# Node stage: last tiles' normalisation run one step earlier, last residual add moved to the Vector engine, and padding rows of the x1 table stored separately

A Trainium2 kernel in raw Bass, reviewed for correctness before it was run.

## The reference

~~~python
import numpy as np
import jax
import jax.numpy as jnp
def _softmax(x, axis=-1):
    return jax.nn.softmax(x, axis=axis)
def _gelu(x):
    return jax.nn.gelu(x, approximate=True)
def _silu(x):
    return jax.nn.silu(x)
def _sigmoid(x):
    return jax.nn.sigmoid(x)
def _layernorm(x, axis=-1, eps=1e-05):
    m = jnp.mean(x, axis=axis, keepdims=True)
    v = jnp.var(x, axis=axis, keepdims=True)
    return (x - m) / jnp.sqrt(v + eps)
def _scatter_add(tgt, idx, src, axis=0):
    return tgt.at[idx].add(src)
def _segment_sum(src, seg, n):
    return jax.ops.segment_sum(src, seg, n)
kernel_name = 'mk_gnn_resnorm_d2_gnn_r32_c5f608'
def setup_inputs(seed: int=0):
    np.random.seed(seed)
    _w = jnp.asarray
    def _rec_inputs():
        import jax
        import jax.numpy as jnp
        _gk = jax.random.key(seed)
        x = -0.0002117 + 1 * jax.random.normal(jax.random.fold_in(_gk, 1), (10000, 512), jnp.float32)
        src = jax.random.randint(jax.random.fold_in(_gk, 2), (5000,), 0, 10000, jnp.int32)
        dst = jnp.minimum((10000 * jax.random.uniform(jax.random.fold_in(_gk, 3), (5000,)) ** 2.0).astype(jnp.int32), 9999)
        _o = jnp.argsort(dst, stable=True)
        src = src[_o]
        dst = dst[_o]
        edge_attr_512 = -8.16379e-05 + 0.999858 * jax.random.normal(jax.random.fold_in(_gk, 12), (5000, 512), jnp.float32)
        return (x, src, dst, edge_attr_512)
    x, src, dst, edge_attr_512 = _rec_inputs()
    def _L0_gnn_setup():
        import jax, jax.numpy as jnp
        import numpy as np
        N_NODES = 50000
        EMBED_DIM = 512
        N_EDGES = 25000
        NEG_SLOPE = 0.01
        key = jax.random.key(seed)
        k1, k2, k3 = jax.random.split(key, 3)
        X = jax.random.normal(k1, (N_NODES, EMBED_DIM), dtype=jnp.float32)
        W = jax.random.normal(k2, (EMBED_DIM, EMBED_DIM), dtype=jnp.float32) / np.sqrt(EMBED_DIM)
        b = jnp.zeros((EMBED_DIM,), dtype=jnp.float32)
        edge_index = jax.random.randint(k3, (2, N_EDGES), 0, N_NODES, dtype=jnp.int32)
        return {'X': X, 'W': W, 'b': b, 'edge_index': edge_index}
    _L0_gnn_all = _L0_gnn_setup()
    _L0_gnn_in = {k: v for k, v in _L0_gnn_all.items() if k in ('W', 'b')}
    del _L0_gnn_all
    def _L1_gnn_setup():
        import jax, jax.numpy as jnp
        import numpy as np
        N = 50000
        E = 6250
        IN = 512
        H = 8
        D = 64
        EPS = 1e-05
        def _xavier(k, out_f, in_f):
            std = float(np.sqrt(2.0 / (in_f + out_f)))
            return jax.random.normal(k, (out_f, in_f), dtype=jnp.float32) * std
        key = jax.random.key(seed)
        ks = jax.random.split(key, 10)
        z = jnp.zeros((H * D,), jnp.float32)
        return {'node_feat': jax.random.normal(ks[0], (N, IN), dtype=jnp.float32), 'edge_feat': jax.random.normal(ks[1], (E, IN), dtype=jnp.float32), 'src': jax.random.randint(ks[2], (E,), 0, N), 'dst': jax.random.randint(ks[3], (E,), 0, N), 'Wq': _xavier(ks[4], H * D, IN), 'bq': z, 'Wr': _xavier(ks[5], H * D, 3 * IN), 'br': z, 'Wk': _xavier(ks[6], H * D, H * D), 'bk': z, 'Wv': _xavier(ks[7], H * D, H * D), 'bv': z, 'Wo': _xavier(ks[8], H * D, H * D), 'bo': z, 'gamma': jnp.ones((IN,), jnp.float32), 'beta': jnp.zeros((IN,), jnp.float32)}
    _L1_gnn_all = _L1_gnn_setup()
    _L1_gnn_in = {k: v for k, v in _L1_gnn_all.items() if k in ('Wq', 'bq', 'Wr', 'br', 'Wk', 'bk', 'Wv', 'bv', 'Wo', 'bo', 'gamma', 'beta')}
    del _L1_gnn_all
    return {'x': x, 'src': src, 'dst': dst, 'edge_attr_512': edge_attr_512, 'L0_gnn_W': _L0_gnn_in['W'], 'L0_gnn_b': _L0_gnn_in['b'], 'L1_gnn_Wq': _L1_gnn_in['Wq'], 'L1_gnn_bq': _L1_gnn_in['bq'], 'L1_gnn_Wr': _L1_gnn_in['Wr'], 'L1_gnn_br': _L1_gnn_in['br'], 'L1_gnn_Wk': _L1_gnn_in['Wk'], 'L1_gnn_bk': _L1_gnn_in['bk'], 'L1_gnn_Wv': _L1_gnn_in['Wv'], 'L1_gnn_bv': _L1_gnn_in['bv'], 'L1_gnn_Wo': _L1_gnn_in['Wo'], 'L1_gnn_bo': _L1_gnn_in['bo'], 'L1_gnn_gamma': _L1_gnn_in['gamma'], 'L1_gnn_beta': _L1_gnn_in['beta']}
def reference(x, src, dst, edge_attr_512, L0_gnn_W, L0_gnn_b, L1_gnn_Wq, L1_gnn_bq, L1_gnn_Wr, L1_gnn_br, L1_gnn_Wk, L1_gnn_bk, L1_gnn_Wv, L1_gnn_bv, L1_gnn_Wo, L1_gnn_bo, L1_gnn_gamma, L1_gnn_beta):
    import jax
    import jax.numpy as jnp
    def _L0_gnn_ref(X, W, b, edge_index):
        import jax, jax.numpy as jnp
        import numpy as np
        N_NODES = 50000
        EMBED_DIM = 512
        N_EDGES = 25000
        NEG_SLOPE = 0.01
        N = X.shape[0]
        loop = jnp.arange(N, dtype=edge_index.dtype)
        src = jnp.concatenate([edge_index[0], loop])
        dst = jnp.concatenate([edge_index[1], loop])
        deg = jax.ops.segment_sum(jnp.ones_like(dst, dtype=X.dtype), dst, num_segments=N)
        dinv = jnp.where(deg > 0, jax.lax.rsqrt(deg), 0.0)
        norm = dinv[src] * dinv[dst]
        H = X @ W
        msgs = H[src] * norm[:, None]
        out = jax.ops.segment_sum(msgs, dst, num_segments=N) + b
        return jnp.where(out >= 0, out, NEG_SLOPE * out)
    def _L1_gnn_ref(node_feat, edge_feat, src, dst, Wq, bq, Wr, br, Wk, bk, Wv, bv, Wo, bo, gamma, beta):
        import jax, jax.numpy as jnp
        import numpy as np
        N = 50000
        E = 6250
        IN = 512
        H = 8
        D = 64
        EPS = 1e-05
        def _xavier(k, out_f, in_f):
            std = float(np.sqrt(2.0 / (in_f + out_f)))
            return jax.random.normal(k, (out_f, in_f), dtype=jnp.float32) * std
        n = node_feat.shape[0]
        e = edge_feat.shape[0]
        scaler = 1.0 / np.sqrt(D)
        x_cat = jnp.concatenate([node_feat[src], node_feat[dst], edge_feat], axis=-1)
        r = x_cat @ Wr.T + br
        q = (node_feat @ Wq.T + bq).reshape(n, H, D)
        k = (r @ Wk.T + bk).reshape(e, H, D)
        v = (r @ Wv.T + bv).reshape(e, H, D)
        a = jnp.einsum('ehd,ehd->eh', q[dst], k) * scaler
        amax = jax.ops.segment_max(a, dst, num_segments=n)
        ae = jnp.exp(a - amax[dst])
        asum = jax.ops.segment_sum(ae, dst, num_segments=n)
        attn = ae / asum[dst]
        m = v * attn[..., None]
        out = jax.ops.segment_sum(m, dst, num_segments=n).reshape(n, H * D)
        out = out @ Wo.T + bo
        out = node_feat + out
        mean = out.mean(axis=0)
        var = jnp.mean(jnp.square(out - mean), axis=0)
        out = (out - mean) * jax.lax.rsqrt(var + EPS) * gamma + beta
        return out
    edge_index = jnp.stack([src, dst])
    x = _layernorm(x + _L0_gnn_ref(x, L0_gnn_W, L0_gnn_b, edge_index), axis=-1)
    x = _layernorm(x + _L1_gnn_ref(x, edge_attr_512, src, dst, L1_gnn_Wq, L1_gnn_bq, L1_gnn_Wr, L1_gnn_br, L1_gnn_Wk, L1_gnn_bk, L1_gnn_Wv, L1_gnn_bv, L1_gnn_Wo, L1_gnn_bo, L1_gnn_gamma, L1_gnn_beta), axis=-1)
    return x
_drawn_inputs = setup_inputs
def setup_inputs(seed=0):
    import zlib
    import numpy as np
    out = dict(_drawn_inputs(seed))
    spreads = {'L0_gnn_b': (0.0, 0.1),
     'L1_gnn_bq': (0.0, 0.8),
     'L1_gnn_br': (0.0, 0.415),
     'L1_gnn_bk': (0.0, 0.8),
     'L1_gnn_bv': (0.0, 0.412),
     'L1_gnn_bo': (0.0, 0.8),
     'L1_gnn_gamma': (1.0, 0.2),
     'L1_gnn_beta': (0.0, 0.1)}
    factors = {}
    for name, (base, spread) in spreads.items():
        noise = np.random.default_rng([zlib.crc32(name.encode()), seed]).standard_normal(out[name].shape)
        drawn = base * np.exp(spread * noise) if base else spread * noise
        out[name] = jnp.asarray(drawn.astype(out[name].dtype))
    for name, factor in factors.items():
        out[name] = (out[name] * factor).astype(out[name].dtype)
    return out
~~~

## The kernel before

This version passed the check below.

Parts that the change does not touch are left out, as marked.

~~~python
from contextlib import ExitStack
import concourse.bass as bass
from concourse import mybir
F32 = mybir.dt.float32
F32R = mybir.dt.float32r
BF16 = mybir.dt.bfloat16
I32 = mybir.dt.int32
ALU = mybir.AluOpType
ACT = mybir.ActivationFunctionType
AX = mybir.AxisListType
P = 128
N = 10000
E = 5000
D = 512
H = 8
K = D // P
NT = -(-N // P)
NP = NT * P
ET = -(-E // P)
EP = ET * P
BE = 2 * P
NB = EP // BE
LAST = N - (NT - 1) * P
BITS = 7
EPS = 1e-5
NEG_SLOPE = 0.01
START = -1e30
WR_EDGE, W0, WR_SRC, WR_DST, WQ, WK, WV, WO = range(8)
NW = 8
WH = K * D // 2
EARLY = 4
PIECE = 192
HOMES = 12
def wait(eng, sem, count):
    if isinstance(count, int) and count <= 0:
        return
    eng.wait_ge(sem, count)
def wait_alone(eng, sem, count, passed):
    eng.wait_ge(sem, count)
    eng.sem_inc(passed, 1)
def landed(j, s, k, ring):
    if isinstance(j, int):
        return 16 * ((j - k) // ring + 1)
    return (j - s) * (16 // ring) + 16 * ((s - k) // ring + 1)
def sweep(eng, n, lag, unroll, head, step, split=None, tail=True, plain=0):
    end = head + (n - plain - head) // unroll * unroll
    for j in range(head):
# ... lines 48 to 55 left out
def load_x1(nc, g, i):
    n = min(4, NT - 4 * i)
    to = g.x1_homes[i % HOMES][:, 0:n * D].rearrange("p (t d) -> p t d", t=n)
    nc.sync.dma_start(to, g.x1_table[4 * i * P:(4 * i + n) * P, :].rearrange("(t p) d -> p t d", p=P)).then_inc((g.node_in + g.x1_out)[i % HOMES], 16)
class Shared:
    pass
def gnn_kernel(nc, x, dst_in, src_in, eid_in, ea, weights, br, bv, rows, out):
# ... lines 63 to 65 left out
    def dram(name, shape, dt):
        return nc.dram_tensor(name, shape, dt, kind="Internal").ap()
# ... lines 68 to 77 left out
    with ExitStack() as whole:
        def sem(name, ctx=whole):
            return ctx.enter_context(nc.semaphore(name))
        def sb(ctx, name, shape, dt=F32):
            return ctx.enter_context(nc.sbuf_tensor(name, shape, dt))
        def banks(ctx, name, n=8):
            return [ctx.enter_context(nc.psum_tensor(f"{name}{i}", [P, 512], F32)) for i in range(n)]
        g.ps = banks(whole, "ps")
        g.passed = sem("wait_passed")
        g.const_in = sem("constants_loaded")
        g.step_v, g.steps = sem("vector_step"), [0]
# ... lines 89 to 145 left out
        def w(half, slot, k, lo=0, n=D):
            return half[:, slot, k * D + lo:k * D + lo + n]
        def product(pe, to, left, right, first, last, onto=False):
            pe.matmul(to, left[0], right[1], start=first, stop=False, skip_group_check=onto)
            pe.matmul(to, left[1], right[0], start=False, stop=False, skip_group_check=onto)
# ... lines 151 to 200 left out
def prologue_stage(nc, g):
    sb, sem = g.sb, g.sem
    R = 4
    RP = 4
    PRE = 11
    LATE = 4
    with ExitStack() as ctx:
# ... lines 208 to 228 left out
        WORSE, SUMMED, IN_PSUM, FLAG = 1, 2, 3, 4
# ... lines 230 to 233 left out
        FLOATS, COLUMNS, HOT, HISTOGRAM, CNT, ROOT, DINV = 1, 2, 4, 5, 6, 7, 8
        idx_ok, cum_ok = sem("gather_columns_ready"), sem("prefix_in_psum")
        start_ok, stored, goes_in, dinv_out = sem("start_ready"), sem("pads_stored"), sem("goes_loaded"), sem("dinv_stored")
        ONES, EPSILON, IDENTITY, TABLES, ZERO = 1, 2, 3, 6, 7
# ... lines 238 to 248 left out
        RUNS, ENDS, CARRIED, CARRY_TURNED, COUNTED, TURNED, DEGREES, ROOTS, DINV_DST = 2, 4, 5, 6, 7, 8, 9, 10, 11
# ... lines 250 to 261 left out
    def sync_program(sp):
# ... lines 263 to 287 left out
        sp.dma_start(g.bv_col[:], g.bv.rearrange("(k p) -> p k", p=P), allow_slow_non_contiguous=True).then_inc(const_in, 16)
        sp.dma_start(g.b_row[:], g.rows[0:1, :].to_broadcast([P, D])).then_inc(const_in, 16)
        sp.dma_start(g.bk_row[:], g.rows[2:3, :].to_broadcast([P, D])).then_inc(const_in, 16)
        sp.wait_ge(start_ok, 2)
# ... lines 292 to 357 left out
    def scalar_program(act):
        def weights_high(i):
            if i < 2:
                act.wait_ge(w_in[(0, 4)[i]], 16)
            else:
                act.wait_ge(w_in[i // 2], 32)
            nc.scalar.copy(g.w_half(g.w_hi, i), g.w_half(g.over_lo, i)).then_inc(w_hi_ok, 1)
# ... lines 365 to 451 left out
    def gpsimd_program(pool):
# ... lines 453 to 470 left out
        with pool.If(flag > 0):
            pool.wait_ge(copied, 48)
            nc.gpsimd.dma_start(ix.dst_row[:], g.dst_in[0:EP, :].rearrange("e c -> (e c)").unsqueeze(0).to_broadcast([P, EP])).then_inc(count_in, 16)
            for i, of in enumerate((g.dst_in, g.src_in, g.eid_in)):
                nc.gpsimd.dma_start(ix.cols[:, i, :], of[0:EP, :].rearrange("(t p) c -> p (t c)", p=P), allow_slow_non_contiguous=True).then_inc(count_in, 16)
            nc.gpsimd.iota(ix.place_row[:], [[1, EP]], base=0, channel_multiplier=0, allow_small_or_imprecise_dtypes=True).then_inc(counted, 1)
            pool.wait_ge(rank_ok, 1)
            with pool.Fori(0, ET) as t:
                nc.gpsimd.tensor_copy(ix.put[:, 0:3], ix.cols[:, :, bass.ds(t, 1)].rearrange("p c t -> p (c t)")).then_inc(put_ok, 1)
                nc.gpsimd.tensor_copy(ix.put[:, 3:4], ix.rank[:, bass.ds(t, 1)]).then_inc(put_ok, 1)
                wait_alone(pool, put_ok, 2 * t + 2, g.passed)
                for i, to in enumerate((g.sdst, g.ssrc, g.seid)):
                    nc.gpsimd.indirect_dma_start(out=to, out_offset=bass.IndirectOffsetOnAxis(ap=ix.put[:, 3:4], axis=0), in_=ix.put[:, i:i + 1], in_offset=None).then_inc(put_out, 16)
                pool.wait_ge(put_out, 48 * t + 48)
# ... lines 485 to 501 left out
    def tensor_program(pe):
# ... lines 503 to 507 left out
        def edge_part(t):
# ... lines 509 to 512 left out
            for k in range(K):
                if t == 0 and k == 2:
                    turn_tables()
                    pe.wait_ge(w_lo_ok, 2)
# ... lines 517 to 582 left out
    def vector_program(dve):
# ... lines 584 to 595 left out
        def scan(t):
# ... lines 597 to 599 left out
            for k in range(K):
                before = run[:, (t - 1) % R, k, P - 1:P] if t else 0.0
                v.tensor_tensor_scan(run[:, t % R, k, :], g.goes_on[:, t * P:(t + 1) * P], ps_x[t % 2][:, k * P:(k + 1) * P],
                                     before, ALU.mult, ALU.add).then_inc(scan_ok, 1)
# ... lines 604 to 611 left out
        with dve.If(flag > 0):
# ... lines 613 to 616 left out
            with dve.Fori(0, ET) as t:
                v.tensor_scalar(ix.one_row[:], ix.dst_row[:], ix.cols_f[:, 0, bass.ds(t, 1)], 0.0, ALU.is_lt, ALU.add,
                                accum_out=ix.less[:, 0, bass.ds(t, 1)]).then_inc(counted, 1)
                dve.wait_ge(counted, 3 * t + 3)
                v.tensor_scalar(ix.one_row[:], ix.dst_row[:], ix.cols_f[:, 0, bass.ds(t, 1)], None, ALU.is_equal).then_inc(counted, 1)
                dve.wait_ge(counted, 3 * t + 4)
                v.scalar_tensor_tensor(ix.one_row[:], ix.place_row[:], ix.cols_f[:, 2, bass.ds(t, 1)], ix.one_row[:], ALU.is_lt, ALU.mult,
                                       accum_out=ix.less[:, 1, bass.ds(t, 1)]).then_inc(counted, 1)
                dve.wait_ge(counted, 3 * t + 5)
            v.tensor_tensor(ix.rank[:], ix.less[:, 0, :], ix.less[:, 1, :], ALU.add).then_inc(rank_ok, 1)
# ... lines 627 to 670 left out
        dve.wait_ge(index_step, ROOT)
        then(v.reciprocal(y, small[:, 0, :]))
        then(v.tensor_tensor(t2, y, y, ALU.mult))
        then(v.tensor_tensor(t2, t2, degree, ALU.mult))
# ... lines 675 to 695 left out
        y, half = deg[:, 2, :], deg[:, 3, :]
        then(v.reciprocal(y, deg[:, 1, :]))
        then(v.tensor_tensor(half, y, y, ALU.mult))
        then(v.tensor_tensor(half, half, deg[:, 0, :], ALU.mult))
        then(v.tensor_scalar(half, half, -0.5, 1.5, ALU.mult, ALU.add))
        v.tensor_tensor(dinv_dst[:], y, half, ALU.mult).then_inc(deg_step, 1)
        low(10)
        low(11)
        for t in ahead(0):
            if t > 11:
                low(t)
        for j in range(NB + 1):
            next_one, next_two = first_and_second(j + 1)
            if j == NB:
                for t in ahead(j)[2:]:
                    low(t)
                continue
            scan(2 * j)
            for t in next_one:
                low(t)
            scan(2 * j + 1)
            for t in next_two:
                low(t)
            if j + 2 < EARLY:
                weights_low(j + 2)
    return sync_program, scalar_program, gpsimd_program, tensor_program, vector_program
def node_stage(nc, g):
    sb, sem = g.sb, g.sem
    with ExitStack() as ctx:
        RX = 8
        RS = 4
        RY = 4
        xr, rn = g.node_x, g.node_sum
        gr = sb(ctx, "node_agg", [P, 2, D])
        g_hi = sb(ctx, "agg_hi", [P, 2, K, P], F32R)
        g_lo = sb(ctx, "agg_lo", [P, 2, K, P], F32R)
        z = sb(ctx, "node_z", [P, 2, D])
        y = sb(ctx, "node_y", [P, RY, D])
        x1 = sb(ctx, "node_x1", [P, RY, D])
        stats = sb(ctx, "node_stats", [P, RY, 6])
        mv = sb(ctx, "node_mv", [P, RY, 4])
        root = sb(ctx, "node_root", [P, RY, 1])
        ps = g.ps
        ps_t, ps_o = ps[0:2], ps[4:8]
        later_in = g.later_in = sem("later_weights_in")
        FIRST_PIECE = 16
        AFTER_PIECES = FIRST_PIECE + (2 * NW - EARLY) * WH // PIECE
        def has_piece(j):
            return not isinstance(j, int) or FIRST_PIECE <= j < AFTER_PIECES
        def piece(half, j):
            return half[:].rearrange("p w n -> p (w n)")[:, bass.ds((j - FIRST_PIECE) * PIECE + EARLY * WH, PIECE)]
        b_in = g.const_in
        open_ok, seed_ok = sem("banks_written"), sem("node_bias_in_psum")
        g.open_ok = open_ok
        x_in, rn_in = g.node_in, g.sum_in
        agg_ok = sem("node_agg_ok")
        turned, hi_ok, lo_ok, mm_ok = (sem(n) for n in ("node_turned", "node_high", "node_low", "node_product"))
        z_ok, leaky_ok, y_ok, stat_ok, root_ok, scale_ok, x1_ok = (sem(n) for n in (
            "node_z_ok", "node_leaky", "node_y_ok", "node_stat", "node_root_ok", "node_scale", "x1_ok"))
        x1_out = g.x1_out = [sem(f"x1_out{s}") for s in range(RY)]
        def by_k(row):
            return row.rearrange("p (k e) -> p k e", k=K)
        def by_k(row):
            return row.rearrange("p (k e) -> p k e", k=K)
    def sync_program(sp):
        def load_later(i):
            at = i * 8 * PIECE + EARLY * WH
            sp.dma_start(g.over_lo[:].rearrange("p w n -> p (w n)")[:, bass.ds(at, 8 * PIECE)].rearrange("p (k n) -> p k n", k=8 * PIECE // D),
                         g.weights[bass.ds(i * (8 * PIECE // K) + EARLY * WH // K, 8 * PIECE // K), :].rearrange("(k p) n -> p k n", p=P)).then_inc(later_in, 16)
        def step(j, s, on):
            if isinstance(j, int) and j == 11:
                load_later(0)
            if s == 0 and not (isinstance(j, int) and (j < FIRST_PIECE or j + 8 >= AFTER_PIECES)):
                sp.wait_ge(later_in, (j - FIRST_PIECE) * 2 + 16)
                load_later((j - FIRST_PIECE) // 8 + 1)
            if on(0) and not (isinstance(j, int) and j < RX):
                wait(sp, y_ok, j - RX + 1)
                sp.dma_start(xr[:, s, :], g.x[bass.ds(j * P, P), :]).then_inc(x_in[s], 16)
            if on(10):
                q = (s - 10) % RY
                sp.wait_ge(x1_ok, j - 9)
                sp.dma_start(g.x1_table[bass.ds((j - 10) * P, P), :], x1[:, q, :]).then_inc(x1_out[q], 16)
        sweep(sp, NT, 10, 8, 16, step)
        sp.wait_ge(b_in, 64)
        for s in range(RY):
            sp.wait_ge(x1_out[s], 16 * ((NT - 1 - s) // RY + 1))
    def gpsimd_program(pool):
        for j in range(-2, NT + 6):
            i = j - 6
            if i >= 0:
                pool.wait_ge(leaky_ok, i + 1)
                pool.wait_ge(agg_ok, min(i + 5, NT))
                wait(pool, x1_ok, i - RY + 1)
                nc.gpsimd.tensor_tensor(y[:, i % RY, :], z[:, i % 2, :], xr[:, i % RX, :], ALU.add).then_inc(y_ok, 1)
            t = j + 2
            if RS <= t < NT:
                wait(pool, agg_ok, t - RS + 1)
                nc.gpsimd.indirect_dma_start(out=rn[:, t % RS, :], out_offset=None, in_=g.sum_table,
                                             in_offset=bass.IndirectOffsetOnAxis(ap=g.last_edge[:, t:t + 1], axis=0)).then_inc(rn_in[t % RS], 16)
        for acc in (g.acc_x, g.acc_xx, g.sum_y, g.sum_xx):
            nc.gpsimd.memset(acc[:], 0.0)
    def scalar_program(act):
        def step(j, s, on):
            if on(6):
                q = (s - 6) % 2
                if isinstance(j, int) and j == 6:
                    for out in g.part_out:
                        act.wait_ge(out, 16 * ET // len(g.part_out))
                act.wait_ge(mm_ok, j - 5)
                wait(act, y_ok, j - 7)
                nc.scalar.copy(z[:, q, :], ps_o[(s - 6) % 4][:]).then_inc(z_ok, 1)
            if on(4):
                h = s % 2
                act.wait_ge(turned, j - 3)
                wait(act, mm_ok, j - 5)
                nc.scalar.copy(g_hi[:, h, :, :], by_k(ps_t[h][:])).then_inc(hi_ok, 1)
            if has_piece(j):
                if s == 0:
                    act.wait_ge(later_in, (j - FIRST_PIECE) * 2 + 16)
                nc.scalar.copy(piece(g.w_hi, j), piece(g.over_lo, j)).then_inc(g.w_hi_ok, 1)
            if on(9):
                q = (s - 9) % RY
                act.wait_ge(stat_ok, 2 * (j - 9) + 2)
                nc.scalar.activation(root[:, q, :], mv[:, q, 1:2], ACT.Sqrt, bias=g.eps[:]).then_inc(root_ok, 1)
            if on(3):
                if isinstance(j, int) and j == 3:
                    act.wait_ge(b_in, 64)
                    act.wait_ge(open_ok, 4)
                wait(act, leaky_ok, j - 6)
                nc.scalar.copy(ps_o[(s - 3) % 4][:], g.b_row[:]).then_inc(seed_ok, 1)
            if on(10):
                q = (s - 10) % RY
                act.wait_ge(scale_ok, 2 * (j - 10) + 2)
                wait(act, x1_out[q], landed(j, s, 10 + RY, RY))
                nc.scalar.activation(x1[:, q, :], y[:, q, :], ACT.Identity, bias=mv[:, q, 3:4], scale=mv[:, q, 2:3]).then_inc(x1_ok, 1)
        sweep(act, NT, 10, 8, 16, step)
    def vector_program(dve):
        v = nc.vector
        def split_edge_bias():
            dve.wait_ge(g.part_mm, ET)
            dve.wait_ge(b_in, 64)
            br_wide = g.br_col[:].unsqueeze(2).to_broadcast([P, K, P])
            to_hi, to_lo = (by_k(h[:, WR_EDGE, 0:K * BE])[:, :, 0:P] for h in (g.w_hi, g.w_lo))
            v.tensor_copy(to_hi, br_wide).then_inc(g.bias_step, 1)
            dve.wait_ge(g.bias_step, 1)
            v.tensor_tensor(to_lo, br_wide, to_hi.bitcast(F32), ALU.subtract).then_inc(g.bias_step, 1)
        def step(j, s, on):
            if isinstance(j, int) and j == 7:
                split_edge_bias()
            if on(4):
                h = s % 2
                dve.wait_ge(hi_ok, j - 3)
                v.tensor_tensor(g_lo[:, h, :, :], by_k(ps_t[h][:]), g_hi[:, h, :, :].bitcast(F32), ALU.subtract).then_inc(lo_ok, 1)
            if on(6):
                h = s % 2
                dve.wait_ge(z_ok, j - 5)
                v.scalar_tensor_tensor(z[:, h, :], ps_o[(s - 6) % 4][:], NEG_SLOPE, z[:, h, :], ALU.mult, ALU.max).then_inc(leaky_ok, 1)
            if on(8):
                m = (s - 8) % RY
                dve.wait_ge(y_ok, j - 7)
                v.bn_stats(stats[:, m, :], y[:, m, :]).then_inc(stat_ok, 1)
            if on(9):
                m9 = (s - 9) % RY
                dve.wait_ge(root_ok, j - 8)
                v.reciprocal(mv[:, m9, 2:3], root[:, m9, :]).then_inc(scale_ok, 1)
            if on(8):
                wait(dve, x1_ok, j - 8 - RY + 1)
                wait_alone(dve, stat_ok, 2 * (j - 8) + 1, g.passed)
                v.bn_aggr(mv[:, m, 0:2], stats[:, m, :]).then_inc(stat_ok, 1)
            if on(9):
                dve.wait_ge(scale_ok, 2 * (j - 9) + 1)
                v.tensor_scalar(mv[:, m9, 3:4], mv[:, m9, 0:1], mv[:, m9, 2:3], -1.0, ALU.mult, ALU.mult).then_inc(scale_ok, 1)
            if on(2):
                h = s % 2
                dve.wait_ge(x_in[(s - 2) % RX], landed(j, s, 2, RX))
                dve.wait_ge(rn_in[(s - 2) % RS], landed(j, s, 2, RS))
                wait(dve, turned, j - 3)
                v.scalar_tensor_tensor(gr[:, h, :], xr[:, (s - 2) % RX, :], g.dinv_sq[:, bass.ds(j - 2, 1)], rn[:, (s - 2) % RS, :], ALU.mult, ALU.add).then_inc(agg_ok, 1)
            if has_piece(j):
                dve.wait_ge(g.w_hi_ok, j - FIRST_PIECE + EARLY + 1)
                v.tensor_tensor(piece(g.w_lo, j), piece(g.over_lo, j), piece(g.w_hi, j).bitcast(F32), ALU.subtract).then_inc(g.w_lo_ok, 1)
        sweep(dve, NT, 9, 8, 16, step)
    def tensor_program(pe):
        def open_banks():
            pe.wait_ge(g.row_ok, ET)
            pe.wait_ge(g.part_ok, ET)
            for bank in ps_o:
                pe.matmul(bank[:], g.w(g.w_hi, W0, 0, 0, P), g.w(g.w_hi, W0, 0), start=True, stop=True).then_inc(open_ok, 1)
        def step(j, s, on):
            if on(5):
                q = (s - 5) % 2
                to = ps_o[(s - 5) % 4][:]
                pe.wait_ge(lo_ok, j - 4)
                pe.wait_ge(seed_ok, j - 4)
                for k in range(K):
                    mm = g.product(pe, to, [h[:, q, k, :] for h in (g_hi, g_lo)],
                                   [g.w(h, W0, k) for h in (g.w_hi, g.w_lo)], False, k == K - 1, onto=True)
                mm.then_inc(mm_ok, 1)
            if on(3):
                h = (s - 3) % 2
                pe.wait_ge(agg_ok, j - 2)
                wait(pe, lo_ok, j - 4)
                for k in range(K):
                    tr = pe.transpose(ps_t[h][:, k * P:(k + 1) * P], gr[:, h, k * P:(k + 1) * P], g.ident[:])
                tr.then_inc(turned, 1)
                if isinstance(j, int) and j == 3:
                    open_banks()
        sweep(pe, NT, 5, 8, 8, step)
    return sync_program, scalar_program, gpsimd_program, tensor_program, vector_program
def edge_stage(nc, g):
    sb, sem = g.sb, g.sem
    SN = 4
    with ExitStack() as ctx:
        idx = sb(ctx, "edge_gather_idx", [P, 2, 3], I32)
        idx2 = sb(ctx, "edge_gather_idx2", [P, 2, 1], I32)
        rows = sb(ctx, "edge_rows", [P, 2, 2, D])
        again = sb(ctx, "dst_rows_again", [P, 2, D])
# ... lines 913 to 928 left out
        ps = g.ps
        ps_r, ps_qk, ps_t, ps_o = ps[0:2], ps[2:4], ps[4:6], ps[6:8]
        def scores(b):
            bank = ps_t[1] if isinstance(b, int) and b == NB - 1 else ps_o[1]
            return bank[0:H, 0:BE]
        xt = [h[:, W0, :].rearrange("p (o k e) -> p o k e", o=2, k=K) for h in (g.w_hi, g.w_lo)]
# ... lines 935 to 945 left out
        BIAS_SPLIT, BIAS_KEYS, BIAS_VALUES, BIASES = 2, 3, 4, 7
# ... lines 947 to 963 left out
        MINE = 5
        coef_wide = sem("coef_wide")
        Z = NB - 1
# ... lines 967 to 970 left out
        late_u = [both, both, k_rows]
        late_o = [ps_o, ps_qk, ps_o]
        late_sq = g.over_lo[:, W0, :].rearrange("p (t d) -> p t d", t=4)
        late_uu = [g.over_hi[:, W0, i * D:(i + 1) * D] for i in range(4)]
        def nodes_up_to(b):
            return min(SN * (b + 1), NT) if isinstance(b, int) else SN * (b + 1)
        def n_nodes(i):
            return LAST if isinstance(i, int) and i == NT - 1 else P
    def sync_program(sp):
        sp.dma_start(bq_row[:], g.rows[1:2, :].to_broadcast([P, D])).then_inc(const_in, 16)
        def step(j, s, on):
            if on(4):
                for q in range(2):
                    sp.wait_ge(u_ok, 2 * (j - 4) + q + 1)
                    sp.dma_start(g.msg_table[bass.ds((j - 4) * BE + q * P, P), :], both[:, q, :]).then_inc(u_out[q], 16)
            if on(0):
                if isinstance(j, int) and j == 0:
                    for q in range(2):
                        sp.wait_ge(rows_in[q], 32)
                wait(sp, gap_ok, j - 1)
                sp.dma_start(goes_b[:, s, :], g.goes_row[0:1, bass.ds(j * BE, BE)].to_broadcast([H, BE])).then_inc(goes_in[s], 16)
            if on(2):
                wait(sp, scan_ok, K * (j - 2))
                sp.wait_ge(cp_ok, j - 1)
                c = g.coef_table[bass.ds(j - 2, 1), :, :].rearrange("b h n -> (b h) n")
                sp.dma_start(c, expo[:].rearrange("h c e -> h (c e)")).then_inc(cp_out, 16)
                sp.wait_ge(cp_out, 16 * (j - 2) + 16)
# ... lines 998 to 1001 left out
            if on(0):
                wait(sp, sq_added, SN * j)
                for q in range(SN):
                    i = j * SN + q
                    if isinstance(i, int) and i >= NT:
                        continue
                    sp.dma_start(node[:, q, :], g.x1_table[bass.ds(i * P, P), :]).then_inc(node_in, 16)
        sweep(sp, NB, 4, 2, 6, step, tail=False, plain=2)
        def store_u(b):
            for q in range(2):
                sp.wait_ge(u_ok, 2 * b + q + 1)
                sp.dma_start(g.msg_table[b * BE + q * P:b * BE + (q + 1) * P, :], late_u[max(b - Z + 2, 0)][:, q, :]).then_inc(u_out[q], 16)
        store_u(Z - 3)
        sp.wait_ge(r_mm, 2 * NB)
# ... lines 1016 to 1040 left out
    def gpsimd_program(pool):
        def gather(j, s, q):
            t = 2 * j + q
            first = isinstance(j, int) and j < 2
            if not (isinstance(j, int) and j == 0):
                if q == 0 and not first:
                    pool.wait_ge(part_in[(s - 1) % 2], 2 * landed(j, s, 1, 2))
                pool.wait_ge(turned, 4 * (j - 1) + 3 + q)
            if not first:
                nc.gpsimd.tensor_copy(idx[:, q, :], g.edge_idx[:, bass.ds(t, 1), 0:3].rearrange("p t c -> p (t c)")).then_inc(idx_ok, 1)
                wait_alone(pool, idx_ok, t - 3, g.passed)
            for o in range(2):
                at = g.edge_idx[:, t, 1 + o:2 + o] if first else idx[:, q, 1 + o:2 + o]
                nc.gpsimd.indirect_dma_start(out=rows[:, q, o, :], out_offset=None, in_=g.x1_table,
                                             in_offset=bass.IndirectOffsetOnAxis(ap=at, axis=0)).then_inc(rows_in[q], 16)
        def gather_part(j, s, q):
            first = isinstance(j, int) and j < 2
            if q == 0 and not first:
                wait_alone(pool, r_turned, 2 * (j - 1), g.passed)
            at = g.edge_idx[:, 2 * j + q, 0:1] if first else idx[:, q, 0:1]
            nc.gpsimd.indirect_dma_start(out=part[:, s, q, :], out_offset=None, in_=g.edge_part,
                                         in_offset=bass.IndirectOffsetOnAxis(ap=at, axis=0)).then_inc(part_in[s], 16)
        for r, out in enumerate(g.x1_out):
            pool.wait_ge(out, 16 * ((NT - 1 - r) // len(g.x1_out) + 1))
        for q in range(2):
            gather(0, 0, q)
# ... lines 1067 to 1073 left out
        def step(j, s, on):
            if on(0):
                if not (isinstance(j, int) and j == 0):
                    gather(j, s, 0)
                    gather(j, s, 1)
# ... lines 1079 to 1095 left out
            if on(3):
                for q in range(2):
                    t = 2 * (j - 3) + q
                    wait(pool, xx_added, t - 1)
                    nc.gpsimd.tensor_copy(idx2[:, q, :], g.edge_idx[:, bass.ds(t, 1), 2]).then_inc(again_idx, 1)
                    wait_alone(pool, again_idx, t + 1, g.passed)
                    nc.gpsimd.indirect_dma_start(out=again[:, q, :], out_offset=None, in_=g.x1_table,
                                                 in_offset=bass.IndirectOffsetOnAxis(ap=idx2[:, q, :], axis=0)).then_inc(again_in[q], 16)
        sweep(pool, NB, 4, 2, 6, step, tail=False)
# ... lines 1105 to 1126 left out
        for i in range(3):
            for q in range(2):
# ... lines 1129 to 1131 left out
                elif i == 1:
                    pool.wait_ge(turned, 4 * NB)
                nc.gpsimd.indirect_dma_start(out=late[i][:, q, :], out_offset=None, in_=g.x1_table,
                                             in_offset=bass.IndirectOffsetOnAxis(ap=g.edge_idx[:, t, 2:3], axis=0)).then_inc(late_in[i][0][q], 16)
        pool.wait_ge(r_turned, 2 * (NB - 1))
# ... lines 1137 to 1153 left out
    def scalar_program(act):
        def high(j, o):
            if not (isinstance(j, int) and j == 0):
                act.wait_ge(r_mm, 2 * j) if o == 0 else act.wait_ge(q_mm, 2 * j)
            for q in range(2):
                act.wait_ge(turned, 4 * j + 2 * o + q + 1)
# ... lines 1160 to 1164 left out
        def step(j, s, on):
            if on(4):
                for q in range(2):
                    t = 2 * (j - 4) + q
                    act.wait_ge(m_added, t + 1)
                    nc.scalar.activation(ps_o[q][:], both[:, q, :], ACT.Square).then_inc(uu_ok, 1)
                    nc.scalar.activation(again[:, q, :], again[:, q, :], ACT.Square).then_inc(xx_ok, 1)
            if on(3):
# ... lines 1173 to 1190 left out
            if on(1):
                act.wait_ge(v_mm, j)
                if isinstance(j, int) and j == 1:
                    act.wait_ge(bias_step, BIASES)
                wait(act, s_lo, j - 2)
# ... lines 1196 to 1218 left out
        for q in range(2):
            sum_square(Z - 3, q, both, ps_o)
            row_square(Z - 3, q, again)
        exponents(Z - 1)
# ... lines 1223 to 1247 left out
    def vector_program(dve):
# ... lines 1249 to 1254 left out
        def maxima(b, s):
            dve.wait_ge(a_t, b + 1)
            dve.wait_ge(goes_in[s], landed(b, s, 0, 2))
            m, st0 = top[:, s, :], start_b[:]
            v.tensor_scalar(st0, goes_b[:, s, :], 1.0, -START, ALU.subtract, ALU.mult).then_inc(mine, 1)
            dve.wait_ge(mine, MINE * b + 1)
            v.tensor_tensor_scan(m[:, 1:], st0, scores(b), m[:, 0:1], ALU.add, ALU.max).then_inc(mine, 1)
            dve.wait_ge(mine, MINE * b + 2)
            wait(dve, cp_out, 16 * b)
# ... lines 1264 to 1268 left out
        def coefficients(b, s):
# ... lines 1270 to 1274 left out
            v.tensor_tensor(expo[:, 0, :], expo[:, 0, :], z[:, 0:BE], ALU.mult)
            v.reciprocal(start_b[:], z[:, 1:]).then_inc(mine, 1)
            dve.wait_ge(mine, MINE * b + 5)
            v.tensor_tensor(expo[:], expo[:], start_b[:].unsqueeze(1).to_broadcast([H, 2, BE]), ALU.mult).then_inc(cp_ok, 1)
# ... lines 1279 to 1307 left out
        def add_part(b, s):
            for q in range(2):
                dve.wait_ge(r_mm, 2 * b + q + 1)
                if q == 0:
                    dve.wait_ge(part_in[s], 2 * landed(b, s, 0, 2))
                v.tensor_tensor(part[:, s, q, :], ps_r[q][:], part[:, s, q, :], ALU.add).then_inc(r_sum, 1)
        def r_low(b):
# ... lines 1315 to 1325 left out
        def step(j, s, on):
# ... lines 1327 to 1329 left out
            if on(4):
                for q in range(2):
# ... lines 1332 to 1336 left out
                    wait(dve, uu_ok, t - 1)
                    v.scalar_tensor_tensor(both[:, q, :], ps_o[q][:], last, again[:, q, :], ALU.mult, ALU.add).then_inc(u_ok, 1)
                    wait(dve, m_added, t)
                    v.scalar_tensor_tensor(g.sum_y[:], ps_o[q][:], last, g.sum_y[:], ALU.mult, ALU.add).then_inc(m_added, 1)
            if on(2):
                for q in range(2):
                    sum_scores(j - 2, q)
            if on(4):
                dve.wait_ge(sq_added, nodes_up_to(j - 2))
                for q in range(2):
                    t = 2 * (j - 4) + q
                    wait(dve, uu_added, t)
                    dve.wait_ge(uu_ok, t + 1)
                    v.tensor_tensor(g.acc_xx[:], g.acc_xx[:], ps_o[q][:], ALU.add).then_inc(uu_added, 1)
            if on(3):
                sums_of_v(j - 3, (s - 3) % 2)
# ... lines 1353 to 1475 left out
    def tensor_program(pe):
# ... lines 1477 to 1515 left out
        def messages(b, q):
# ... lines 1517 to 1519 left out
            else:
                pe.wait_ge(gap_ok, b + 2)
            by_rows(ps_o[q][:], lambda k: [h[:, k, q * P:(q + 1) * P] for h in st], WO).then_inc(o_mm, 1)
        def keys(b, q):
            pe.wait_ge(q_ok, 2 * b + q + 1)
# ... lines 1525 to 1601 left out
def finish_stage(nc, g):
    sb, sem = g.sb, g.sem
    R = 12
    RY = 8
    RM = 8
    AHEAD, EARLY_COPIES = 10, 6
    PAIR, NORM = 12, 15
    STATS, PAIRED = 3, 5
    with ExitStack() as ctx:
# ... lines 1611 to 1635 left out
        def quarter(slot, j):
            return slot[:, j % 4 * D:(j % 4 + 1) * D]
        def x1(j):
            return quarter(g.x1_homes[j // 4 % HOMES], j)
        def u(j):
# ... lines 1641 to 1657 left out
        BANKS = 4 + len(sum_banks)
        SCALE_IN_PSUM, SCALE_ROW = 1, 2
# ... lines 1660 to 1666 left out
    def copy_ahead(act, j):
        i = j // 4
        act.wait_ge(x_in[i % HOMES], x_before[i % HOMES] + 16 * (i // HOMES + 1))
        wait(act, sum_ok, j - R + 1)
        nc.scalar.copy(u(j), x1(j)).then_inc(u_ok, 1)
    g.load_consts, g.copy_ahead = load_consts, copy_ahead
    def sync_program(sp):
# ... lines 1674 to 1679 left out
        for j in range(NT):
# ... lines 1681 to 1685 left out
            sp.wait_ge(norm_ok, j + 1)
            sp.dma_start(g.out[j * P:j * P + r, :], y(j)[0:r, :]).then_inc(y_out[j % RY], 16)
        sp.wait_ge(const_in, 128)
        for s in range(RY):
            sp.wait_ge(y_out[s], y_before[s] + 16 * ((NT - 1 - s) // RY + 1))
    def gpsimd_program(pool):
        pool.wait_ge(g.coef_scanned, K * (NB - 1))
# ... lines 1693 to 1700 left out
    def tensor_program(pe):
# ... lines 1702 to 1722 left out
        for j in range(NT):
            pe.wait_ge(u_ok, j + 1)
            pe.wait_ge(us_ok, j + 1)
            pe.matmul(bank(j), ones_r[:], shift[:].rearrange("p k n -> p (k n)"), start=False, stop=False, skip_group_check=True)
            pe.matmul(bank(j), g.ident[:], x1(j), start=False, stop=True, skip_group_check=True).then_inc(sum_ok, 1)
    def scalar_program(act):
        nc.scalar.activation(root[:, 0, :], g.eps[:], ACT.Sqrt)
# ... lines 1730 to 1738 left out
        for k in range(AHEAD, NT + NORM):
# ... lines 1740 to 1742 left out
            if 0 <= j < NT and (j % 2 == 1 or j == NT - 1):
                m = j // 2 * 2 % RM
                act.wait_ge(stat_ok, 2 * j + 2)
                n = j % 2 + 1
                nc.scalar.activation(root[:, m:m + n, :], mv[:, m:m + n, 1:2], ACT.Sqrt, bias=g.eps[:]).then_inc(root_ok, 1)
            j = k - NORM
            if j >= 0:
                act.wait_ge(scale_ok, 2 * (j // 2) + 2)
                wait(act, y_out[j % RY], y_before[j % RY] + 16 * (j // RY))
                nc.scalar.activation(y(j), bank(j), ACT.Identity, bias=bias[:, j % RM, :], scale=rstd[:, j % RM, :]).then_inc(norm_ok, 1)
    def vector_program(dve):
# ... lines 1754 to 1765 left out
        then(v.scalar_tensor_tensor(var[:], ps[0][:, K:2 * K], 1.0 / N, var[:], ALU.mult, ALU.subtract))
        v.tensor_scalar(var[:], var[:], 0.0, None, ALU.max).then_inc(var_ok, 1)
        then(v.tensor_tensor(mean[:], mean[:], consts[:, 0, :], ALU.add))
        then(v.tensor_tensor(mean[:], consts[:, 0, :], mean[:], ALU.subtract))
# ... lines 1770 to 1787 left out
        for k in range(NT + PAIRED + 1):
# ... lines 1789 to 1791 left out
            if 0 <= stat < NT:
                dve.wait_ge(sum_ok, stat + 1)
                v.bn_stats(stats[:, stat % RM, :], bank(stat)).then_inc(stat_ok, 1)
            if pair:
                dve.wait_ge(root_ok, done // 2 + 1)
                v.reciprocal(rstd[:, m:m + n, :], root[:, m:m + n, :]).then_inc(scale_ok, 1)
            if k < NT:
                dve.wait_ge(u_in[k % R], u_before[k % R] + 16 * (k // R + 1))
# ... lines 1800 to 1803 left out
            if pair:
                dve.wait_ge(scale_ok, done // 2 * 2 + 1)
                v.scalar_tensor_tensor(bias[:, m:m + n, :], mv[:, m:m + n, 0:1], -1.0, rstd[:, m:m + n, :], ALU.mult, ALU.mult).then_inc(scale_ok, 1)
            if 0 <= stat < NT:
                wait(dve, norm_ok, stat - RM + 1)
                wait_alone(dve, stat_ok, 2 * stat + 1, g.passed)
                v.bn_aggr(mv[:, stat % RM, :], stats[:, stat % RM, :]).then_inc(stat_ok, 1)
    return sync_program, scalar_program, gpsimd_program, tensor_program, vector_program
_OUTS = [((N, D), "float32")]
def kernel(**inputs):
# ... lines 1814 to 1836 left out
    args = [nc.dram_tensor(k, v.shape, mybir.dt.from_np(v.dtype), kind="ExternalInput").ap() for k, v in arrays.items()]
    out = nc.dram_tensor("out_0_dram", (N, D), F32, kind="ExternalOutput").ap()
# ... lines 1839 to 1842 left out
~~~

## The change

The change shortens the drain of the node pipeline. From tile 67 on, the statistics, root, scale and store-side normalisation run one step earlier, by handling tiles 66 and 67 in one step. The residual add of the final tile moves from GpSimd to the Vector engine, which has just produced its input. Only 32 rows of the final tile wait for the normalisation; the remaining padding rows of the table are filled early from the bias row.

~~~diff
--- before.py
+++ after.py
@@ -743,8 +743,19 @@
         def has_piece(j):
             return not isinstance(j, int) or FIRST_PIECE <= j < AFTER_PIECES
         def piece(half, j):
             return half[:].rearrange("p w n -> p (w n)")[:, bass.ds((j - FIRST_PIECE) * PIECE + EARLY * WH, PIECE)]
+        CLOSE = 66
+        def tiles_at(j, lag):
+            if not isinstance(j, int) or j < CLOSE + lag:
+                tiles = [j - lag]
+            elif j == CLOSE + lag:
+                tiles = [j - lag, j - lag + 1]
+            else:
+                tiles = [j - lag + 1]
+            return [t for t in tiles if not isinstance(t, int) or 0 <= t < NT]
+        KEPT = 32
+        pad_out = sem("pad_rows_out")
         b_in = g.const_in
         open_ok, seed_ok = sem("banks_written"), sem("node_bias_in_psum")
         g.open_ok = open_ok
         x_in, rn_in = g.node_in, g.sum_in
@@ -773,17 +784,22 @@
                 sp.dma_start(xr[:, s, :], g.x[bass.ds(j * P, P), :]).then_inc(x_in[s], 16)
             if on(10):
                 q = (s - 10) % RY
                 sp.wait_ge(x1_ok, j - 9)
-                sp.dma_start(g.x1_table[bass.ds((j - 10) * P, P), :], x1[:, q, :]).then_inc(x1_out[q], 16)
+                n = KEPT if isinstance(j, int) and j - 10 == NT - 1 else P
+                sp.dma_start(g.x1_table[bass.ds((j - 10) * P, n), :], x1[0:n, q, :]).then_inc(x1_out[q], 16)
+            if isinstance(j, int) and j == 15:
+                sp.wait_ge(b_in, 64)
+                sp.dma_start(g.x1_table[(NT - 1) * P + KEPT:NT * P, :], g.b_row[KEPT:P, :]).then_inc(pad_out, 16)
         sweep(sp, NT, 10, 8, 16, step)
+        sp.wait_ge(pad_out, 16)
         sp.wait_ge(b_in, 64)
         for s in range(RY):
             sp.wait_ge(x1_out[s], 16 * ((NT - 1 - s) // RY + 1))
     def gpsimd_program(pool):
         for j in range(-2, NT + 6):
             i = j - 6
-            if i >= 0:
+            if 0 <= i < NT - 1:
                 pool.wait_ge(leaky_ok, i + 1)
                 pool.wait_ge(agg_ok, min(i + 5, NT))
                 wait(pool, x1_ok, i - RY + 1)
                 nc.gpsimd.tensor_tensor(y[:, i % RY, :], z[:, i % 2, :], xr[:, i % RX, :], ALU.add).then_inc(y_ok, 1)
@@ -812,22 +828,22 @@
             if has_piece(j):
                 if s == 0:
                     act.wait_ge(later_in, (j - FIRST_PIECE) * 2 + 16)
                 nc.scalar.copy(piece(g.w_hi, j), piece(g.over_lo, j)).then_inc(g.w_hi_ok, 1)
-            if on(9):
-                q = (s - 9) % RY
-                act.wait_ge(stat_ok, 2 * (j - 9) + 2)
+            for t in tiles_at(j, 9):
+                q = t % RY if isinstance(t, int) else (s - 9) % RY
+                act.wait_ge(stat_ok, 2 * t + 2)
                 nc.scalar.activation(root[:, q, :], mv[:, q, 1:2], ACT.Sqrt, bias=g.eps[:]).then_inc(root_ok, 1)
             if on(3):
                 if isinstance(j, int) and j == 3:
                     act.wait_ge(b_in, 64)
                     act.wait_ge(open_ok, 4)
                 wait(act, leaky_ok, j - 6)
                 nc.scalar.copy(ps_o[(s - 3) % 4][:], g.b_row[:]).then_inc(seed_ok, 1)
-            if on(10):
-                q = (s - 10) % RY
-                act.wait_ge(scale_ok, 2 * (j - 10) + 2)
-                wait(act, x1_out[q], landed(j, s, 10 + RY, RY))
+            for t in tiles_at(j, 10):
+                q = t % RY if isinstance(t, int) else (s - 10) % RY
+                act.wait_ge(scale_ok, 2 * t + 2)
+                wait(act, x1_out[q], 16 * (t // RY) if isinstance(t, int) else landed(j, s, 10 + RY, RY))
                 nc.scalar.activation(x1[:, q, :], y[:, q, :], ACT.Identity, bias=mv[:, q, 3:4], scale=mv[:, q, 2:3]).then_inc(x1_ok, 1)
         sweep(act, NT, 10, 8, 16, step)
     def vector_program(dve):
         v = nc.vector
@@ -838,34 +854,52 @@
             to_hi, to_lo = (by_k(h[:, WR_EDGE, 0:K * BE])[:, :, 0:P] for h in (g.w_hi, g.w_lo))
             v.tensor_copy(to_hi, br_wide).then_inc(g.bias_step, 1)
             dve.wait_ge(g.bias_step, 1)
             v.tensor_tensor(to_lo, br_wide, to_hi.bitcast(F32), ALU.subtract).then_inc(g.bias_step, 1)
+        def leaky(j, s):
+            h = s % 2
+            dve.wait_ge(z_ok, j - 5)
+            v.scalar_tensor_tensor(z[:, h, :], ps_o[(s - 6) % 4][:], NEG_SLOPE, z[:, h, :], ALU.mult, ALU.max).then_inc(leaky_ok, 1)
+        def scales(j, s):
+            for t in tiles_at(j, 9):
+                m9 = t % RY if isinstance(t, int) else (s - 9) % RY
+                dve.wait_ge(root_ok, t + 1)
+                v.reciprocal(mv[:, m9, 2:3], root[:, m9, :]).then_inc(scale_ok, 1)
+        def biases(j, s):
+            for t in tiles_at(j, 9):
+                m9 = t % RY if isinstance(t, int) else (s - 9) % RY
+                dve.wait_ge(scale_ok, 2 * t + 1)
+                v.tensor_scalar(mv[:, m9, 3:4], mv[:, m9, 0:1], mv[:, m9, 2:3], -1.0, ALU.mult, ALU.mult).then_inc(scale_ok, 1)
         def step(j, s, on):
+            last = isinstance(j, int) and j == NT + 5
+            h = s % 2
             if isinstance(j, int) and j == 7:
                 split_edge_bias()
             if on(4):
                 h = s % 2
                 dve.wait_ge(hi_ok, j - 3)
                 v.tensor_tensor(g_lo[:, h, :, :], by_k(ps_t[h][:]), g_hi[:, h, :, :].bitcast(F32), ALU.subtract).then_inc(lo_ok, 1)
-            if on(6):
-                h = s % 2
-                dve.wait_ge(z_ok, j - 5)
-                v.scalar_tensor_tensor(z[:, h, :], ps_o[(s - 6) % 4][:], NEG_SLOPE, z[:, h, :], ALU.mult, ALU.max).then_inc(leaky_ok, 1)
-            if on(8):
-                m = (s - 8) % RY
-                dve.wait_ge(y_ok, j - 7)
+            if on(6) and not last:
+                leaky(j, s)
+            for i, t in enumerate(tiles_at(j, 8)):
+                m = t % RY if isinstance(t, int) else (s - 8) % RY
+                dve.wait_ge(y_ok, t + 1)
                 v.bn_stats(stats[:, m, :], y[:, m, :]).then_inc(stat_ok, 1)
-            if on(9):
-                m9 = (s - 9) % RY
-                dve.wait_ge(root_ok, j - 8)
-                v.reciprocal(mv[:, m9, 2:3], root[:, m9, :]).then_inc(scale_ok, 1)
-            if on(8):
-                wait(dve, x1_ok, j - 8 - RY + 1)
-                wait_alone(dve, stat_ok, 2 * (j - 8) + 1, g.passed)
+                if i == 0 and last:
+                    leaky(j, s)
+                    dve.wait_ge(leaky_ok, NT)
+                    wait(dve, x1_ok, NT - RY)
+                    v.tensor_tensor(y[:, (NT - 1) % RY, :], z[:, h, :], xr[:, (NT - 1) % RX, :], ALU.add).then_inc(y_ok, 1)
+                if i == 0:
+                    scales(j, s)
+                wait(dve, x1_ok, t - RY + 1)
+                wait_alone(dve, stat_ok, 2 * t + 1, g.passed)
                 v.bn_aggr(mv[:, m, 0:2], stats[:, m, :]).then_inc(stat_ok, 1)
-            if on(9):
-                dve.wait_ge(scale_ok, 2 * (j - 9) + 1)
-                v.tensor_scalar(mv[:, m9, 3:4], mv[:, m9, 0:1], mv[:, m9, 2:3], -1.0, ALU.mult, ALU.mult).then_inc(scale_ok, 1)
+                if i == 0:
+                    biases(j, s)
+            if not tiles_at(j, 8):
+                scales(j, s)
+                biases(j, s)
             if on(2):
                 h = s % 2
                 dve.wait_ge(x_in[(s - 2) % RX], landed(j, s, 2, RX))
                 dve.wait_ge(rn_in[(s - 2) % RS], landed(j, s, 2, RS))
~~~

## The check

The check is the build for the chip, then a run in the instruction-level simulator with its race detector on. The run must end, and the outputs must be finite and agree with the reference within bounds. The ways it can end:

A. it passes
B. a data race: two accesses to the same memory (SBUF, PSUM or DRAM) that nothing orders, a PSUM bank conflict among them
C. a semaphore race: a wait that different increments can meet, or an increment or clear that is not ordered with a wait and can change what the wait sees
D. deadlock or hang: instructions wait on each other for ever, whether the build finds the cycle, the simulator stops, or the run times out
E. NaN or inf turns up in an output or on the way
F. wrong values: finite, but they differ from the reference by more than the check allows
G. a read of memory that was never written or still holds another tile's data, or an access out of bounds
H. the build refuses the kernel: no space, an operand or instruction that the hardware rules do not allow, or a check of the builder such as low-precision accumulation
I. the chip stops the program with an error

## The review, before the run

**Schedule.** NT = 79. The Scalar and Vector sweeps are static up to j = 15, looped over 16..71 and static from 72. `CLOSE` + lag is 74, 75 and 76, so every doubled step falls in the static tail. `tiles_at` gives each tile exactly once per lag: at lag 8 j=74 gives [66, 67] and j=85 gives 78, and tile 79 is filtered out. In the loop `t` is `j - lag`, as before.

**Least trusted: `scale_ok` around tiles 66 and 67.** Each tile adds two counts, reciprocal then bias. The Scalar engine waits `2 * t + 2` before reading `mv[:, q, 2:3]` and `mv[:, q, 3:4]`. That formula needs the order r66, b66, r67, b67.

At Vector j=75, `scales` loops over both tiles, then `bn_aggr(68)` runs, then `biases` loops over both. `scale_ok` enters the step at 132.
- Reciprocal 66 makes it 133.
- Reciprocal 67 makes it 134.
- Bias 66 makes it 135.
- Bias 67 makes it 136.

At Scalar j=76, x1(66) waits for 2*66+2 = 134, which reciprocal 67 already meets. It then reads `mv[:, 2, 3:4]`, which bias 66 has yet to write.

Other waits that could order the two, all on Scalar by that point:
- `stat_ok` ≥ 138 is `bn_aggr(68)`, which precedes bias 66 in Vector order.
- `leaky_ok` ≥ 70 is earlier in Vector j=75.
- `mm_ok` ≥ 71 and `turned` ≥ 73 rest on `lo_ok` and `agg_ok` from Vector j=74.
- `y_ok` ≥ 69 rests on `agg_ok` ≥ 73, also Vector j=74.
- `x1_out[2]` ≥ 256 is the store of tile 62.

None covers bias 66, so the write and the read are unordered. In practice the seed copy between root(68) and x1(66) probably lets the bias land first, so values may be right; an ordering-based detector should still report it. x1(67) waits for 136 and is safe. Inside `biases` the waits 133 and 135 are sound.

**Second doubt: padding rows.** `pad_out` is waited on only by sync, after its sweep. The first edge-stage gathers from `g.x1_table` wait only on `g.x1_out`. DMAs on one queue do not complete in order (the Trainium skill, "DMA: Bandwidth & Descriptors"). If a gather counts as touching rows 10016 and up, that may be unordered too. Sync's own `node` loads are ordered.

**Checked and found safe**
- `y_ok` now has two incrementers. Vector waits for 78 (`bn_stats(77)`) before its own increment, so pool's 78 come first. Scalar's wait for 77 precedes z copy 78, on which the increment depends. Sync's last wait, 71, precedes store(70), which x1(74) needs and the increment waits for.
- The moved add: z slot 0 is ordered by `leaky_ok` ≥ 79, xr slot 6 by the earlier `x_in` wait, and y slot 2 by `x1_ok` ≥ 75.
- Deadlock: Vector j=84 needs x1(74) at Scalar j=83, which needs bias 74 at Vector j=82. `bn_stats(67)` at j=74 needs pool i=67, hence `agg_ok` ≥ 72 from Vector j=73. No cycle found.
- `stat_ok`: stats 66, aggregate 66, stats 67, aggregate 67 run in order, so 133 to 136 match their waits.
- `x1_out`: 16*(t//4) equals the old `landed` value.
- `mv` reuse: `bn_aggr(t)` waits for x1(t-4).
- Stored rows: 9984..10015 plus 10016..10111 cover the table, so nothing is left unwritten.
- Numerics: same arithmetic; padding rows hold finite bias values.

Chances: A 0.14, B 0.75, C 0.04, D 0.02, E 0.01, F 0.02, G 0.01, H 0.01, I 0.00.

Forecast: B

## The result

The version failed with a data race.

~~~text
RaceCondition: Single-core race (core 0)
READ(node_mv) without proper synchronization with prior op WRITE(node_mv) which is DVE instruction #799, but this READ is only synchronized with DVE instructions through #798.
Prior Instruction I-10087 : DVE TensorScalarPtr wait:S[node_scale]>=133 out=[dt.float32@node_mv_set+11:[[16, 128], [1, 1]]] in=[dt.float32@node_mv_set+8:[[16, 128], [1, 1]], dt.float32@node_mv_set+10:[[16, 128], [1, 1]], -1] op0=AluOpType.mult reverse0=False op1=AluOpType.mult reverse1=False apply_transpose=False is_tensor_scalar_addr=False is_scalar_tensor_tensor=False is_tensor_tensor_scan=False negate_second_output=False  update:S[node_scale]++1
Current Instruction I-2147 : ACT Activation wait:S[x1_out2]>=256 out=[dt.float32@node_x1_set+1024:[[2048, 128], [1, 512]]] in=[dt.float32@node_y_set+1024:[[2048, 128], [1, 512]], dt.float32@node_mv_set+11:[[16, 128], [1, 1]], dt.float32@node_mv_set+10:[[16, 128], [1, 1]], 0] func=ActivationFunctionType.Identity  update:S[x1_ok]++1
~~~

## The repair

A later version passed the same check. Against the failing version:

~~~diff
--- before.py
+++ after.py
@@ -853,28 +853,36 @@
             br_wide = g.br_col[:].unsqueeze(2).to_broadcast([P, K, P])
             to_hi, to_lo = (by_k(h[:, WR_EDGE, 0:K * BE])[:, :, 0:P] for h in (g.w_hi, g.w_lo))
             v.tensor_copy(to_hi, br_wide).then_inc(g.bias_step, 1)
             dve.wait_ge(g.bias_step, 1)
             v.tensor_tensor(to_lo, br_wide, to_hi.bitcast(F32), ALU.subtract).then_inc(g.bias_step, 1)
         def leaky(j, s):
             h = s % 2
             dve.wait_ge(z_ok, j - 5)
             v.scalar_tensor_tensor(z[:, h, :], ps_o[(s - 6) % 4][:], NEG_SLOPE, z[:, h, :], ALU.mult, ALU.max).then_inc(leaky_ok, 1)
+        def scale(j, s, t):
+            m9 = t % RY if isinstance(t, int) else (s - 9) % RY
+            dve.wait_ge(root_ok, t + 1)
+            v.reciprocal(mv[:, m9, 2:3], root[:, m9, :]).then_inc(scale_ok, 1)
+        def bias(j, s, t):
+            m9 = t % RY if isinstance(t, int) else (s - 9) % RY
+            dve.wait_ge(scale_ok, 2 * t + 1)
+            v.tensor_scalar(mv[:, m9, 3:4], mv[:, m9, 0:1], mv[:, m9, 2:3], -1.0, ALU.mult, ALU.mult).then_inc(scale_ok, 1)
         def scales(j, s):
-            for t in tiles_at(j, 9):
-                m9 = t % RY if isinstance(t, int) else (s - 9) % RY
-                dve.wait_ge(root_ok, t + 1)
-                v.reciprocal(mv[:, m9, 2:3], root[:, m9, :]).then_inc(scale_ok, 1)
+            for t in tiles_at(j, 9)[:1]:
+                scale(j, s, t)
         def biases(j, s):
-            for t in tiles_at(j, 9):
-                m9 = t % RY if isinstance(t, int) else (s - 9) % RY
-                dve.wait_ge(scale_ok, 2 * t + 1)
-                v.tensor_scalar(mv[:, m9, 3:4], mv[:, m9, 0:1], mv[:, m9, 2:3], -1.0, ALU.mult, ALU.mult).then_inc(scale_ok, 1)
+            tiles = tiles_at(j, 9)
+            for t in tiles[:1]:
+                bias(j, s, t)
+            for t in tiles[1:]:
+                scale(j, s, t)
+                bias(j, s, t)
         def step(j, s, on):
             last = isinstance(j, int) and j == NT + 5
             h = s % 2
             if isinstance(j, int) and j == 7:
                 split_edge_bias()
             if on(4):
                 h = s % 2
                 dve.wait_ge(hi_ok, j - 3)
                 v.tensor_tensor(g_lo[:, h, :, :], by_k(ps_t[h][:]), g_hi[:, h, :, :].bitcast(F32), ALU.subtract).then_inc(lo_ok, 1)
~~~

## Why

`scale_ok` carries two increments per tile: one from the reciprocal in `scales` and one from the bias in `biases`. The Scalar engine reads both results after a single wait, `act.wait_ge(scale_ok, 2 * t + 2)`. That count means "bias t is written" only if the increments run reciprocal, bias, reciprocal, bias, tile by tile.

The change breaks that order in one step. On Vector at j = 75, `tiles_at(j, 9)` returns [66, 67]. Both helpers loop over the whole list, and `bn_aggr` for tile 68 runs between them. Tiles 0 to 65 have left the count at 132. It then runs:
- reciprocal 66: 133
- reciprocal 67: 134
- bias 66: 135
- bias 67: 136

On Scalar at j = 76, x1 of tile 66 waits for 2*66+2 = 134. Reciprocal 67 meets that, and bias 66 is not covered.

The message fits number by number. The prior instruction waits `S[node_scale]>=133`, which is 2*66+1. It writes `node_mv_set+11`, which is slot 2, column 3, and 66 % 4 = 2. The reader waits `S[x1_out2]>=256`, which is 16*(66//4). It reads the same `node_mv_set+11` as its bias and writes x1 slot 2.

The reader is synchronised with Vector "through #798", and the write is #799. In code order the Vector instruction just before bias 66 is `bn_aggr` of tile 68. Scalar did wait for that one, in root 68 of the same step (`stat_ok` at 2*68+2 = 138). That #798 is this `bn_aggr` is inferred from the order; the message does not name it.

Two places in the repair carry the cure. `for t in tiles_at(j, 9)[:1]:` limits `scales` to the first tile. `for t in tiles[1:]:` in `biases` runs the second tile's reciprocal directly before its own bias, after the first tile's bias. The order at j = 75 becomes reciprocal 66, `bn_aggr` 68, bias 66, reciprocal 67, bias 67.

Now 134 is reached only by bias 66, 135 by reciprocal 67 and 136 by bias 67. So 2t+1 and 2t+2 again name what they were meant to name. This cures the fault: the existing wait now orders the write before the read, and no wait was added or loosened.

Splitting out `scale` and `bias` as per-tile helpers only makes this order easy to write. Their bodies, waits included, are the old loop bodies. Steps with one tile emit the same instructions in the same order as before.

The repair leaves untouched the early store of the padding rows, the 32-row final store, the residual add moved to Vector, and the doubled statistics, root and x1 steps. The version with them unchanged passed, so the check has nothing against them. Whether the gathers from `g.x1_table` need a wait on `pad_out`, and why the check did not object to its absence, is not settled. Neither is whether the failing version's values would have been right.

## On a chip

It could do harm: the engines run independently and only semaphores order them (the Trainium skill, "Trainium Architecture — The Big Picture"), so Scalar may read `mv[:, 2, 3:4]` before bias 66 is written. It would then find the bias of tile 62, the slot's previous user, and tile 66 would come out finite but wrong. By the code the window is narrow, since bias 66 directly follows the `bn_aggr` that root 68 waits for and Scalar still runs root 68 and the seed copy before the read; no chip run is shown.

## The review in hindsight

The review was right in letter, place and mechanism. The deciding step was to write out the semaphore values across the doubled step and set them against the wait: "x1(66) waits for 2*66+2 = 134, which reciprocal 67 already meets."

It then went through the other waits Scalar had passed and found none that covers bias 66. In particular it noted that "`stat_ok` ≥ 138 is `bn_aggr(68)`, which precedes bias 66 in Vector order". That fits the tool's "through #798" against #799.

Its second doubt, the padding rows guarded only by sync's wait on `pad_out`, was not borne out by the check. The repaired version keeps that code and passed. The review stated the doubt conditionally, on whether a gather counts as touching rows from 10016 up, and what is shown does not answer that condition.

## What to carry to other kernels

When one semaphore is incremented several times per item and the waits use a formula such as 2t+2, the formula assumes a fixed interleaving of the increments. If a change handles two items in one step, write out the count after every increment: looping each phase over both items turns a, b, a, b into a, a, b, b, and the wait for the first item's b is met by the second item's a. Then list every other wait the reader has passed and see whether any of them covers the missing write. Here all the increments come from one engine, and emitting each item's increments together, in item order, restored the meaning of the count without a new semaphore.
